# A change to a kernel

A Trainium2 kernel in raw Bass. Each change is traced through the code before it is run; then its result is given, and at the end why.

## The inputs

From the reference program:

~~~python
kernel_name = 'mk_adaln_ffn_d2_seqx_r8_a4c9dd'
~~~

The reference program's inputs, by name, type and shape:

~~~text
x: float32 [128, 32, 512]
itok_B_78_3631: int32 [128]
itok_B_3_7: int32 [128]
L0_cond_log_dt: float32 [32]
L0_cond_C: float32 [32, 64, 2]
L0_cond_log_A_real: float32 [32, 64]
L0_cond_A_imag: float32 [32, 64]
L0_cond_D: float32 [32]
L0_ffn_base_w: float32 [512, 512]
L0_ffn_base_b: float32 [512]
L0_ffn_A: float32 [64, 512]
L0_ffn_B: float32 [16, 512, 64]
L0_ffn_router_w: float32 [16, 512]
L1_cond_weight: float32 [8, 512, 512]
L1_ffn_weight: float32 [512, 512]
L1_ffn_bias: float32 [512]
L1_ffn_centroids: float32 [64, 512]
L1_ffn_assignments: int32 [512]
~~~

## The kernel

This version passes the check below. Parts that the changes do not touch are left out, as marked.

~~~python
import math
from contextlib import ExitStack
import concourse.bass as bass
from concourse import mybir
P = 128
B, H, L = 128, 32, 512
LB = L // P
NM = 64
E, R = 16, 64
AR = R + E
IDS = 8
C = 64
GH = 4
NG = H // GH
XB = 3
TB = 4
NT = B // TB + IDS - 1
TD = 6
TK = 3
NTD = 40
NS = -(-NT // TD)
PAIRS = NT // 3
XR = 6
DR = 4
RB = 6
FA, FB = 16, 32
# ... lines 27 to 30 left out
DOTS = 6
NWT = LB + 1
PREP = [("expert", e) for e in range(E)] + [("ffn", k) for k in range(LB)] + [("centroids", 0)]
HW = L // 2 + AR // 2
# ... lines 35 to 42 left out
PTS = 6
NMERGE = LB * IDS
ORDER = (4, 5, 6, 7, 0, 1, 2, 3)
MERGE_BATCH = [2, 3, 5, 6, 8, 9] + list(range(11, 17))
NM2 = len(MERGE_BATCH)
# ... lines 48 to 50 left out
KEPT = 12
NP = NT - KEPT
SHRINK = 24
# ... lines 54 to 73 left out
def build(nc, x, lengths, adapter_ids, log_dt, ssm_c, log_a_real, a_imag, ssm_d, base_w, base_b,
          lora_a, lora_b, router_w, cond_w, ffn_w, ffn_bias, centroids, assignments, out):
    ctx = ExitStack()
    def sem(name):
        return ctx.enter_context(nc.semaphore(name))
    def alloc(stack, name, shape, dt=F32):
        return stack.enter_context(nc.sbuf_tensor(name, shape, dt))
    k_dram = nc.dram_tensor("k_rev", (2, H, KPITCH), F32, kind="Internal").ap()
    x1_dram = nc.dram_tensor("x1_base_sorted", (B * H, L), F32, kind="Internal").ap()
    d_dram = nc.dram_tensor("expert_deltas_sorted", (D_ROWS, L), F32, kind="Internal").ap()
    x1_tile = nc.dram_tensor("x1_by_tile", (NT, P, L), F32, kind="Internal").ap()
# ... lines 85 to 95 stand in the diff
        scratch = ExitStack()
        flat = alloc(scratch, "setup", [P, 8 * 1024])
        scratch.close()
        bw = alloc(l0, "lora_b_hi_over_lo", [P, E, L], F32R)
        sk = [alloc(l0, f"hankel_{n}", [P, 2, L], F32R) for n in range(GH)]
        before_u = ExitStack()
        w_rev = alloc(before_u, "base_w_reversed", [P, LB, L])
        before_u.close()
        uT = [[alloc(l0, f"uT_{m}_{n}", [P, LB, B], F32R) for m in ("hi", "lo")] for n in range(2)]
        before_y = ExitStack()
        ctb = [alloc(before_y, f"merged_cT_{n}", [C, L])[:, :] for n in range(2)]
        before_y.close()
        yT = [[alloc(l0, f"yT_{m}_{n}", [P, LB, B], F32R) for m in ("hi", "lo")] for n in range(2)]
# ... lines 109 to 225 left out
        oh_at = carve(IDS)
# ... lines 227 to 237 left out
        l0.close()
        l1 = ExitStack()
        unmerged = ExitStack()
        mw_f32 = [alloc(unmerged, f"merged_w_{n}_place", [P, IDS, LB, L]) for n in ("hi", "lo")]
# ... lines 242 to 252 stand in the diff
        alloc(raws, "ffn_w_here", [P, 2 * LB * L])
        raw_b = alloc(raws, "cond_w_raw_2", [P, LB, L])
        alloc(raws, "two_rows_here", [P, 2 * L])
        cent_raw = wide[0:C, :]
        raws.close()
        raw = [w_id[:, :, :], raw_a[:, :, :], raw_b[:, :, :], raw_late[:, :, :], mw_f32[0][:, 6, :, :], raw_a[:, :, :]]
        raw += [mw_f32[1][:, e, :, :] for e in (6, 7)]
        merged_all = ExitStack()
        kept = [alloc(merged_all, f"dense_kept_{n}", [P, L]) for n in range(4)]
        alloc(merged_all, "x1_rows_here", [P, LB, L])
        kept += [alloc(merged_all, f"dense_kept_{n}", [P, L]) for n in range(4, KEPT)]
        merged_all.close()
        fold = ExitStack()
        w_sp = [[alloc(fold, f"cond_w_{m}_{n}", [P, LB, P], F32R) for m in ("hi", "lo")] for n in range(2)]
        x_ring = alloc(fold, "x1_rows", [P, LB, L])
        f_w = [alloc(fold, f"ffn_wT_{n}", [P, LB, L], F32R) for n in ("hi", "lo")]
        xts = [[alloc(fold, f"x1T_{m}_{n}", [P, LB, P], F32R) for m in ("hi", "lo")] for n in range(2)]
        rows2 = alloc(fold, "two_rows", [P, 2, L])
        dots = alloc(fold, "dots", [P, TD, C])
        dexp = alloc(fold, "dots_exp", [P, TD, C])
        hits = dexp
        hitmax = alloc(fold, "hit_any_of_step", [P, TD, C])
        hitany = alloc(fold, "hit_any", [P, C])
        dmax = alloc(fold, "dots_max", [P, TD])
        dsum = alloc(fold, "dots_sum", [P, TD])
        dthr = alloc(fold, "dots_threshold", [P, TD])
        query = alloc(fold, "query_sel", [P, NTD])
        ones = alloc(fold, "ones", [P, P])
        csel = alloc(fold, "cluster_sel", [C, P])
        cidx = alloc(fold, "cluster_index", [C, 1])
        onehot = wide[0:C, :]
        after_centroids = ExitStack()
        b1_bc = alloc(after_centroids, "ffn_bias_bc", [P, L])
# ... lines 286 to 288 left out
        rows = [w_id[:, n, :] for n in range(2, LB)] + [rows2[:, n, :] for n in range(2)]
        rows += [x_ring[:, n, :] for n in (LB - 1, 0)]
        rows_kept = [x_ring[:, n, :] for n in (1, 2)]
        rowsel = w_id[:, 1, :]
        w_flat = w_id[:, :, :].rearrange("p a l -> p (a l)")
        w_blk = [w_flat[:, L * n:L * n + L].rearrange("p (a k) -> p a k", a=LB) for n in range(2)]
        last = ORDER[-1]
        xr = [x_ring[:, n, :] for n in range(LB)] + [mw_f32[0][:, last, n, :] for n in range(2)]
        dr = [rows2[:, :, :], w_id[:, 2:4, :]] + [mw_f32[1][:, last, 2 * n:2 * n + 2, :] for n in range(2)]
# ... lines 298 to 300 left out
        gh = [xts[n][0][:, :, :].rearrange("p k b -> p (k b)") for n in range(2)]
        gl = [xts[n][1][:, :, :].rearrange("p k b -> p (k b)") for n in range(2)]
        l1.close()
        def bank(name):
            return ctx.enter_context(nc.psum_tensor(name, [P, 512], F32))
        accp = [ctx.enter_context(nc.psum_tensor(f"acc{j}", [P, 2, 512], F32)) for j in range(GH // 2)]
# ... lines 307 to 313 stand in the diff
        s_bl = sem("lora_b_loaded")
        s_cst = sem("pool_constants_ready")
        s_id = sem("ident_ready")
        s_pool = sem("pool_chain")
        s_dve = sem("dve_setup_chain")
        s_dn = sem("dve_layer1_chain")
# ... lines 320 to 381 left out
        cw_lo = sem("cond_w_lo")
        m_ps = sem("merged_in_psum")
        m_hi = sem("merged_hi")
        m_lo = sem("merged_lo")
# ... lines 386 to 388 left out
        mc_hi = sem("merged_c_hi")
        mc_ev = sem("merged_c_ready")
        s_l1c = sem("layer1_consts")
        s_xr = [sem(f"base_rows_loaded_{n}") for n in range(XR)]
# ... lines 393 to 401 stand in the diff
        dt_sh = sem("dots_shifted_ready")
        dt_exp = sem("dots_exp_ready")
        cnt_ps = sem("hit_counts_in_psum")
        cs_rdy = sem("cluster_sel_ready")
# ... lines 406 to 416 stand in the diff
        s_kout = sem("kept_out_stored")
        s_out = [sem(f"out_stored_{n}") for n in range(RB)]
        block = ctx.enter_context(nc.Block())
        def weight_out(k, part):
            if k < LB:
                return wa[part][:, k, :, 0:L // 2]
            return wa[part][:, :, :, L // 2:HW]
        def weight_bank(k):
            return acc[k] if k < GH else wb[1]
        def weight_in_psum(k, cols):
            src = weight_bank(k)[:, 0:cols]
            if k < LB:
                return src.rearrange("p (h c) -> p h c", h=2)
            return src.rearrange("p (k h c) -> p k h c", k=LB, h=2)
        def prep_lows(t):
            return sum(kind != "centroids" for kind, n in PREP[:t])
        def x_buf(t):
            return t % XR if t < SHRINK else t % LB
# ... lines 435 to 442 left out
        def merge_bank(m):
            return bb[m % 2][:, :] if m < NM2 else acc[m % LB]
# ... lines 445 to 454 left out
        def merges_at(t):
            return [m for m in range(NM2, NMERGE) if MERGE_TURN[m] == t]
        class Chain:
            def __init__(self, eng, s, base=0):
                self.eng, self.s, self.base, self.n = eng, s, base, 0
                self.others = {}
            def after(self, ins, other=None):
                if other is not None:
                    self.others[other.name] = self.others.get(other.name, 0) + 1
                    ins.then_inc(other, 1)
                    self.eng.wait_ge(other, self.others[other.name])
                    return
                self.n += 1
                ins.then_inc(self.s, 1)
                self.eng.wait_ge(self.s, self.base + self.n)
# ... lines 470 to 473 left out
        def load_hankel(sp, g, i):
            src = hankel[:, :, bass.ds(GH * g + i, 1), :].rearrange("p s h l -> p s (h l)")
            sp.dma_start(sk[i][:, :, :].bitcast(F32), src).then_inc(s_sk[i], 16)
# ... lines 477 to 484 left out
        def _(sp):
            sp.dma_start(c_raw, ssm_c).then_inc(s_par, 16)
            sp.dma_start(modes[:, 0, :], twice(log_a_real)).then_inc(s_par, 16)
            sp.dma_start(len_i, bass.AP(lengths.tensor, 0, [[0, P], [1, B]])).then_inc(s_db, 16)
            sp.dma_start(ids_ri, bass.AP(adapter_ids.tensor, 0, [[0, P], [1, B]])).then_inc(s_db, 16)
            sp.dma_start(ids_ci, adapter_ids.rearrange("(b a) -> b a", a=1)).then_inc(s_db, 16)
# ... lines 491 to 646 left out
        def _(pool):
# ... lines 648 to 711 left out
            pool.wait_ge(s_db, 80)
# ... lines 713 to 715 left out
            def y_low(h):
                pool.wait_ge(y_hi, h + 1)
                g.tensor_tensor(yT[h % 2][1][:, :, :], y32[h % 2][:, :, :], yT[h % 2][0][:, :, :].bitcast(F32),
                                ALU.subtract).then_inc(y_lo, 1)
# ... lines 720 to 764 left out
            for m, (n, at) in enumerate(FILLS):
                g.indirect_dma_start(rec_dram.rearrange("(t n) c -> t (n c)", n=n),
                                     bass.IndirectOffsetOnAxis(ap=f_row[:, m:m + 1], axis=0),
                                     pad[:, at:at + n, :].rearrange("p j c -> p (j c)"), None,
                                     bounds_check=last_fill[n], oob_is_err=False).then_inc(s_fill, 16)
            store_x1(NG - 1)
            for s in range(SLOTS):
                b, j = s // SB, s % SB
                pool.wait_ge(d_ev, s + 1)
                to_row = pt[b % PTS][:, j, R:REC].bitcast(U32)
                g.indirect_dma_start(d_dram, bass.IndirectOffsetOnAxis(ap=to_row, axis=0), dl[s % DL],
                                     None, bounds_check=last_d, oob_is_err=True).then_inc(s_add[s % DL], 16)
            pool.wait_ge(t_rdy, 5)
# ... lines 778 to 783 stand in the diff
                pool.wait_ge(s_xr[x_buf(t)], 16 * turns(x_buf, t))
                pool.wait_ge(s_dr[d_buf(t)], 16 * turns(d_buf, t))
                chain.after(g.tensor_tensor(x, x, d[:, 0, :], ALU.add))
                g.tensor_tensor(x, x, d[:, 1, :], ALU.add).then_inc(x1_sum, 1)
            out_rows = out.rearrange("b h l -> (b h) l")
            def store_out(t, src, s):
                g.indirect_dma_start(out_rows, bass.IndirectOffsetOnAxis(ap=slot_row[:, t:t + 1], axis=0),
                                     src, None, bounds_check=last_row, oob_is_err=False).then_inc(s, 16)
            def finish(i):
                n = i % RB
                pool.wait_ge(ft_sel, i + 1)
                pool.wait_ge(s_rl[n], 16 * (i // RB + 1))
                g.tensor_tensor(outt[n][:, :], outt[n][:, :], rows[n], ALU.add).then_inc(o_rdy, 1)
                pool.wait_ge(o_rdy, i + 1)
                store_out(i, outt[n][:, :], s_out[n])
            for i in range(NP):
                finish(i)
                if i % 2 and i // 2 < KEPT:
                    pool.wait_ge(k_rdy, i // 2 + 1)
                    store_out(NP + i // 2, kept[i // 2][:, :], s_kout)
        @block.scalar
        def _(act):
            a = nc.scalar
            act.dma_start(dt_bc, bass.AP(log_dt.tensor, 0, [[0, P], [1, H]])).then_inc(s_par, 16)
# ... lines 808 to 811 left out
            for q in (0, 2):
                a.activation(par[:, q, :], bb[1][:, 0:H], ACT.Exp).then_inc(s_dt, 1)
# ... lines 814 to 827 left out
            for n in range(4):
                a.activation(w_rev[:, n, :].rearrange("p (k q) -> p k q", q=P),
                             w_id[:, n, :].rearrange("p (k q) -> p k q", q=P)[:, :, ::-1], ACT.Copy).then_inc(s_rev, 1)
            a.activation(ar_rev.rearrange("p (k q) -> p k q", q=P),
                         ar_raw.rearrange("p (k q) -> p k q", q=P)[:, :, ::-1], ACT.Copy).then_inc(s_rev, 1)
            def weight_high(k):
                act.wait_ge(s_wps, k + 1)
                cols = LB * AR if k == NWT - 1 else L
                a.activation(weight_out(k, 0), weight_in_psum(k, cols), ACT.Copy).then_inc(s_whi, 1)
            for k in range(NWT):
                weight_high(k)
            for n in range(2):
                act.wait_ge(s_kps, n + 1)
                a.activation(k_split[0][:, H // 2 * n:H // 2 * n + H // 2, :],
                             bb[n][0:FA, :].rearrange("a (h b) -> a h b", b=FB), ACT.Copy).then_inc(s_khi, 1)
            def u_high(h):
# ... lines 844 to 846 left out
                a.activation(uT[h % 2][0][:, :, :], wb[0][:, :], ACT.Copy).then_inc(u_hi, 1)
            def y_high(h):
# ... lines 849 to 851 left out
                a.activation(yT[h % 2][0][:, :, :], y32[h % 2][:, :, :], ACT.Copy).then_inc(y_hi, 1)
            def ar_evac(h):
# ... lines 854 to 857 left out
                a.activation(ar[gr % 2][:, i, :].rearrange("p (m c) -> p m c", m=2), accp[h % 2][:, :, L // 2:HW],
                             ACT.Copy).then_inc(ar_ev, 1)
            def prepare_high(t):
# ... lines 861 to 870 left out
                a.activation(o, bb[1][0:o.shape[0], 0:o.shape[1]], ACT.Copy).then_inc(pr_hi, 1)
# ... lines 872 to 889 left out
            def centroids_copy(e):
# ... lines 891 to 893 left out
                a.activation(ctb[e % 2], centroid_bank(e), ACT.Copy).then_inc(ct_ev, 1)
# ... lines 895 to 898 left out
            def split_high(m):
                act.wait_ge(s_raw[m % 2], 16 * (m // 2 + 2))
                if m >= 2:
                    act.wait_ge(m_ps, m - 1)
                a.activation(w_sp[m % 2][0][:, :, :], w_blk[m % 2], ACT.Copy).then_inc(cw_hi, 1)
            def merged_high(m):
                act.wait_ge(m_ps, m + 1)
                e, k = merged(m)
                if m == NMERGE - 2:
                    act.wait_ge(xd_ps, SHRINK)
                    for t in (SHRINK - 2, SHRINK - 1):
                        act.wait_ge(s_xst[x_buf(t)], 16 * turns(x_buf, t))
                a.activation(mw[0][:, e, k, :], merge_bank(m), ACT.Copy).then_inc(m_hi, 1)
            def gated_high(b):
# ... lines 913 to 915 left out
                for half in (slice(0, R), slice(R, P)):
                    a.activation(gh[b % 2][half, :], wb[b % 2][0:R, :], ACT.Copy).then_inc(gh_rdy, 1)
# ... lines 918 to 932 left out
            for b in range(NBATCH):
# ... lines 934 to 938 left out
                if b in MERGE_BATCH:
                    m = MERGE_BATCH.index(b)
                    merged_high(m)
                    split_high(m + 2)
                if b in MC_BATCH:
                    centroids_copy(MC_BATCH[b])
                    centroids_high(MC_BATCH[b])
                if b + 4 < NBATCH:
                    if b >= 2:
# ... lines 948 to 988 stand in the diff
                                            S[x0] if isinstance(x0, str) else x0,
                                            S[x1] if isinstance(x1, str) else x1, op))
            def ts(o, x0, s0, s1, op0, op1):
                chain.after(v.tensor_scalar(S[o] if isinstance(o, str) else o,
# ... lines 993 to 997 left out
            chain.after(v.tensor_copy(aim, bb[0][:, 0:H]))
            dve.wait_ge(s_dt, 1)
            tt("th", aim, "dt", ALU.mult)
            ts("tu", "th", 1.0 / (2.0 * math.pi), None, ALU.mult, ALU.bypass)
            ts("tr", "tu", MAGIC, MAGIC, ALU.add, ALU.subtract)
            v.tensor_tensor(S["t0"], S["tu"], S["tr"], ALU.subtract).then_inc(s_t0, 1)
# ... lines 1004 to 1012 left out
            v.scalar_tensor_tensor(v_ph, v_tmp, MAGIC, v_ph, ALU.subtract, ALU.subtract).then_inc(s_fr, 1)
# ... lines 1014 to 1020 left out
            v.tensor_tensor(a_ph, a_ph, a_tmp, ALU.subtract).then_inc(s_fr, 1)
# ... lines 1022 to 1056 left out
            def weight_low(k, cols):
                dve.wait_ge(s_whi, k + 1)
                v.tensor_tensor(weight_out(k, 1), weight_in_psum(k, cols), weight_out(k, 0).bitcast(F32),
                                ALU.subtract).then_inc(s_wlo, 1)
# ... lines 1061 to 1164 left out
            ch = chain
# ... lines 1166 to 1256 left out
            st = ch
# ... lines 1258 to 1285 left out
            def centroids_low(e):
                dve.wait_ge(mc_hi, e + 1)
                v.tensor_tensor(mc[:, e, :, C:2 * C], bb[1][:, 0:LB * C].rearrange("p (k c) -> p k c", k=LB),
                                mc[:, e, :, 0:C].bitcast(F32), ALU.subtract).then_inc(mc_ev, 1)
            centroids_low(0)
            dve.wait_ge(tb_ps, 1)
            v.tensor_copy(page_row[:, :], wb[0][0:1, 0:P]).then_inc(tb_rdy, 1)
            v.tensor_copy(exp_row[:, :], wb[0][0:1, P:2 * P]).then_inc(tb_rdy, 1)
# ... lines 1294 to 1299 left out
            def delta_out(s):
# ... lines 1301 to 1304 left out
                v.tensor_tensor(dl[s % DL], acc[j], b0_bc[:, :], ALU.add).then_inc(d_ev, 1)
            def split_low(m):
                dve.wait_ge(cw_hi, m + 1)
                v.tensor_tensor(w_sp[m % 2][1][:, :, :], w_blk[m % 2], w_sp[m % 2][0][:, :, :].bitcast(F32),
                                ALU.subtract).then_inc(cw_lo, 1)
            def merged_low(m):
                dve.wait_ge(m_hi, m + 1)
                e, k = merged(m)
                if m == NMERGE - LB:
                    dve.wait_ge(x1_sum, SHRINK)
                v.tensor_tensor(mw[1][:, e, k, :], merge_bank(m), mw[0][:, e, k, :].bitcast(F32), ALU.subtract
                                ).then_inc(m_lo, 1)
# ... lines 1317 to 1321 left out
            for b in range(NBATCH):
# ... lines 1323 to 1327 left out
                for j in range(SB):
                    delta_out(SB * b + j)
                    if b in MERGE_BATCH and j == 0:
                        merged_low(MERGE_BATCH.index(b))
                    if b in MERGE_BATCH and j == 1:
# ... lines 1333 to 1453 stand in the diff
            pe.wait_ge(s_id, 1)
            pe.wait_ge(s_stk, 1)
            nc.tensor.transpose(bb[1][:, 0:H], modes[:, 0, :], ident[0:H, 0:H])
            for n, q in enumerate((1, 2, 3, 2)):
                last = nc.tensor.transpose(bb[0][:, H * n:H * n + H], modes[:, q, :], ident[0:H, 0:H])
            last.then_inc(s_parP, 1)
            def weight(k):
                bank = weight_bank(k)
                if k < LB:
                    pe.wait_ge(s_rev, 4)
                    src = [(w_rev[:, a, P * k:P * k + P], P * a) for a in range(4)]
                else:
                    pe.wait_ge(s_rev, 5)
                    src = [(ar_rev[:, P * a:P * a + P], AR * a) for a in range(LB)]
                for s, at in src:
                    rows, cols = s.shape[0], s.shape[1]
                    last = nc.tensor.transpose(bank[0:cols, at:at + rows], s, ident[0:rows, 0:rows])
                last.then_inc(s_wps, 1)
# ... lines 1472 to 1474 left out
            for n in range(2):
                mm(bb[n][0:FA, :], d_at, d_row[:, L * n:L * n + L], start=True, stop=False)
                for h in range(H // 2 * n, H // 2 * n + H // 2):
                    last = mm(bb[n][0:FA, FB * (h % 16):FB * (h % 16) + FB], a_ph[:, 0, h, :], v_ph[:, h, :],
                              start=False, stop=h % 16 == 15)
                last.then_inc(s_kps, 1)
            def u_transpose(h):
# ... lines 1482 to 1485 left out
                for k in range(LB):
                    last = nc.tensor.transpose(wb[0][:, P * k:P * k + P], xg[gr % XB][:, i, P * k:P * k + P],
                                               ident[:, :])
                last.then_inc(u_ps, 1)
            def y_conv(h):
# ... lines 1491 to 1495 left out
                for d in range(LB):
                    cols = slice(L - P * (d + 1), L - P * d)
                    for a, b in ((0, 0), (0, 1), (1, 0)):
                        last = mm(wb[1][:, P * d:L], sk[i][:, a, cols],
                                  uT[h % 2][b][:, 0:LB - d, :].rearrange("p k b -> p (k b)"),
                                  start=(d == 0 and a == 0 and b == 0), stop=(d == LB - 1 and a == 1))
                last.then_inc(y_ps, 1)
            def prepare(t):
# ... lines 1504 to 1507 left out
                if kind == "expert":
                    pe.wait_ge(s_bl, 64)
                    for a in range(4):
                        last = nc.tensor.transpose(bb[1][0:R, P * a:P * a + P], b_raw[:, a, n, :], ident[:, :])
                elif kind == "ffn":
                    pe.wait_ge(s_fwl, 32)
                    for a in range(4):
                        last = nc.tensor.transpose(bb[1][:, P * a:P * a + P], w_id[:, a, P * n:P * n + P], ident[:, :])
                else:
                    for a in range(LB):
                        last = nc.tensor.transpose(bb[1][:, C * a:C * a + C], cent_raw[:, P * a:P * a + P],
                                                   ident[0:C, 0:C])
                last.then_inc(pr_ps, 1)
            def places(gr):
# ... lines 1522 to 1526 left out
                for i in range(GH):
                    n = GH - i
                    last = mm(bb[0][:, E * (i + 1):(GH + 1) * E].rearrange("p (o e) -> p o e", o=n), ones_b[:, :],
                              rcomb[:, i:i + 1, :].broadcast_to([P, n, E]), start=False, stop=(i == GH - 1))
                last.then_inc(pf_ps, 1)
            def base(h):
# ... lines 1533 to 1535 left out
                for a, b in ((0, 0), (0, 1), (1, 0)):
                    for k in range(LB):
                        for m in range(2):
                            last = mm(accp[h % 2][:, m, 0:HW], yT[h % 2][a][:, k, :], wa[b][:, k, m, :],
                                      start=(a == b == k == 0), stop=(a == 1 and k == LB - 1))
                last.then_inc(b_done, 1)
            def sort_tables():
# ... lines 1543 to 1546 left out
                for k, at in ((0, 64), (1, 128)):
                    for q in range(TB):
                        last = mm(bb[0][0:1, at:at + NTD], first_of[:, k:k + 1], match[:, q, :],
                                  start=(q == 0), stop=(q == TB - 1))
                last.then_inc(t_tab, 1)
# ... lines 1552 to 1570 left out
            def centroids(e, waits=0):
# ... lines 1572 to 1579 left out
                if waits:
                    pe.wait_ge(m_lo, waits)
                for o in range(LB):
                    last = mm(centroid_bank(e), f_c[:, o, :], raw[e][:, o, :], start=(o == 0), stop=(o == LB - 1))
                last.then_inc(ct_mm, 1)
            def centroids_back(e):
                pe.wait_ge(ct_ev, e + 1)
                if e:
                    pe.wait_ge(mc_ev, e)
                for k in range(LB):
                    last = mm(bb[1][:, C * k:C * k + C], ctb[e % 2][:, P * k:P * k + P], ident[0:C, 0:C],
                              start=True, stop=True)
                last.then_inc(mc_ps, 1)
            def slot_rows():
                pe.wait_ge(tb_ev, 1)
                mm(wb[0][0:1, 0:P], s_tab[:, 0:1], ident[:, :], start=True, stop=True)
                mm(wb[0][0:1, P:2 * P], s_tab[:, 1:2], ident[:, :], start=True, stop=True).then_inc(tb_ps, 1)
# ... lines 1597 to 1600 left out
            for e in range(1, MC_FIRST):
                centroids(e)
                if e > 1:
                    centroids_back(e - 1)
# ... lines 1605 to 1622 stand in the diff
                    pe.wait_ge(gl_rdy, b - 1)
                for j in range(SB):
                    last = nc.tensor.transpose(wb[b % 2][0:R, P * j:P * j + P], pt[b % PTS][:, j, 0:R], ident[:, :])
                last.then_inc(tp_ps, 1)
            def experts_of(b):
                return [pe.value_load(exp_row[0:1, s:s + 1], min_val=0, max_val=E - 1)
                        for s in range(SB * b, SB * b + SB)]
            def experts(b, numbers):
# ... lines 1631 to 1634 left out
                for j, e in enumerate(numbers):
# ... lines 1636 to 1643 left out
            numbers = experts_of(0)
            transpose_gated(0)
            for b in range(NBATCH):
# ... lines 1647 to 1649 left out
                if b in MERGE_BATCH:
                    merge(MERGE_BATCH.index(b), mc_before(b))
# ... lines 1652 to 1654 left out
                experts(b, numbers)
# ... lines 1656 to 1658 left out
                    coming = experts_of(b + 1)
                numbers = coming
            def transpose_rows(src, bank):
                for k in range(LB):
# ... lines 1663 to 1683 stand in the diff
                        last = mm(bank[:, at:at + cols], xts[t % 2][a][:, k, :],
                                  mc[:, bass.ds(ad, 1), k, 0:cols].rearrange("p e f -> p (e f)"),
                                  start=(a == k == 0), stop=(a == 1 and k == LB - 1))
# ... lines 1687 to 1747 stand in the diff
_OUTS = [((B, H, L), "float32")]
def kernel(**inputs):
    import numpy as _np
    import concourse.bacc as _bacc
# ... lines 1752 to 1766 left out
~~~

## The check

Each version is built for the chip and then run in the instruction-level simulator with its race detector on. The run must end, and the outputs must be finite and agree with the reference within bounds. A version can fail by a data race, a semaphore race, a deadlock, NaN or inf, wrong values, a read of memory that it has not written, or a refusal by the build. The simulator fills memory that was never written with NaN and refuses most reads of bytes that still belong to an earlier tile. The race detector takes semaphore waits and drains, with what follows from them, as order. Queue order serves between TensorE's matmuls and transposes, except in the row-tile case below; on another engine it does not order a compute instruction's write after an earlier compute instruction's read, whatever the distance. It also counts as data races, when nothing orders them, two engines on one PSUM bank and 32-partition quadrant, reads included; two matmuls from different row tiles of one tiling mode into one bank and quadrant; and two Pool instructions in which different Q7 cores both read or both write the same 16 partitions, the cores being counted from each operand's start partition. A wait on an engine's compute instruction covers its earlier compute instructions. Most reads of SBUF or PSUM bytes last written under another tensor's name are refused, padding included.

## Change 1, to the kernel above

~~~diff
--- before.py
+++ after.py
@@ -85,11 +85,15 @@
     rec_dram = nc.dram_tensor("gated_by_expert", (REC_ROWS, REC), F32, kind="Internal").ap()
     with ctx:
         ident = alloc(ctx, "ident", [P, P])
+        ones_r = alloc(ctx, "ones_r", [P, P], F32R)
         tile_id = alloc(ctx, "tile_adapter", [1, NTD], I32)
         tile_src = alloc(ctx, "tile_of_part", [1, NTD], I32)
         sort_row = alloc(ctx, "sorted_row", [P, NG], U32)
         slot_off = alloc(ctx, "slot_threshold_added", [P, NTD])
         slot_row = alloc(ctx, "slot_out_row", [P, NTD], U32)
+        after_blocks = ExitStack()
+        bias_rows = alloc(after_blocks, "ffn_bias_hi_and_lo", [P, L], F32R)
+        after_blocks.close()
         w_id = alloc(ctx, "cond_w", [P, LB, L])
         wide = alloc(ctx, "centroids_then_assignments", [P, L])
         l0 = ExitStack()
@@ -242,11 +246,10 @@
         unmerged.close()
         mw = [alloc(l1, f"merged_w_{n}", [P, IDS, LB, L], F32R) for n in ("hi", "lo")]
         after_dots = ExitStack()
-        dense = [alloc(after_dots, f"dense_{n}", [P, L]) for n in range(2)]
         outt = [alloc(after_dots, f"out_tile_{n}", [P, L]) for n in range(RB)]
         after_dots.close()
         mc = alloc(l1, "merged_c", [P, IDS, LB, 2 * C], F32R)
-        assert (2 + RB) * L <= IDS * LB * 2 * C
+        assert RB * L <= IDS * LB * 2 * C
         raws = ExitStack()
         raw_late = alloc(raws, "cond_w_raw_3", [P, LB, L])
         raw_a = alloc(raws, "cond_w_raw_1", [P, LB, L])
@@ -307,7 +310,7 @@
         acc = [accp[i // 2][:, i % 2, :] for i in range(GH)]
         wb = [bank(f"work{i}") for i in range(2)]
         bb = [bank(f"bcast{i}") for i in range(2)]
-        db = acc + [t[:, :] for t in bb]
+        masked_kept, rowsel_ps = bb[0][:, :], bb[1][:, :]
         s_par = sem("params_loaded")
         s_db = sem("small_inputs_loaded")
         s_w0l = sem("base_w_a_router_loaded")
@@ -393,9 +396,9 @@
         s_dr = [sem(f"deltas_loaded_{n}") for n in range(DR)]
         x1_sum = sem("x1_rows_ready")
         s_xst = [sem(f"x1_tile_stored_{n}") for n in range(XR)]
-        xd_ps = sem("dots_x1T_in_psum")
-        xd_hi = sem("dots_x1T_hi")
-        xd_lo = sem("dots_x1T_lo")
+        xd_ps = sem("x1T_in_psum")
+        xd_hi = sem("x1T_hi")
+        xd_lo = sem("x1T_lo")
         dm_ps = sem("dots_in_psum")
         dt_half = sem("dots_halves_copied")
         dt_ev = sem("dots_evacuated")
@@ -406,11 +409,9 @@
         rs_ps = sem("row_sel_in_psum")
         s_rl = [sem(f"rows_loaded_{n}") for n in range(RB)]
         s_rk = [sem(f"rows_of_kept_loaded_{n}") for n in range(2)]
-        xe_ps = sem("x1T_in_psum")
-        xe_hi = sem("x1T_hi")
-        xe_lo = sem("x1T_lo")
         ft_ps = sem("dense_in_psum")
         ft_ev = sem("dense_evacuated")
+        br_rdy = sem("bias_rows_ready")
         ft_sel = sem("dense_selected")
         o_rdy = sem("out_tile_ready")
         k_rdy = sem("kept_out_tile_ready")
@@ -778,6 +779,7 @@
             pool.wait_ge(mc_ps, IDS)
             g.memset(hitmax[:, :, :], 0.0).then_inc(s_l1c, 1)
             g.memset(ones[:, :], 1.0).then_inc(s_l1c, 1)
+            g.memset(ones_r[:, :].bitcast(F32), 1.0).then_inc(s_l1c, 1)
             g.iota(cidx[:, :], [[0, 1]], base=0, channel_multiplier=1, **imprecise).then_inc(s_l1c, 1)
             for t in range(NT):
                 x, d = xr[x_buf(t)], dr[d_buf(t)]
@@ -948,41 +950,64 @@
                         for s in range(SB * (b - 2), SB * (b - 2) + SB):
                             act.wait_ge(s_add[s % DL], 16 * (s // DL + 1))
                     load_page(act, SB * (b + 4) + SB - 1)
-            def x_high(t, n, ps, hi):
-                act.wait_ge(ps, t + 1)
-                a.activation(xts[n][0][:, :, :], wb[n][:, :], ACT.Copy).then_inc(hi, 1)
+            def x_high(t):
+                act.wait_ge(xd_ps, t + 1)
+                a.activation(xts[t % 2][0][:, :, :], wb[t % 2][:, :], ACT.Copy).then_inc(xd_hi, 1)
             def dots_exp(st):
                 act.wait_ge(dt_sh, st + 1)
                 n = min(TD, NT - TD * st)
                 a.activation(dexp[:, 0:n, :], dots[:, 0:n, :], ACT.Exp, scale=10.0).then_inc(dt_exp, 1)
-            def merge_out(m):
-                merged_high(m)
+            def split_after(m):
                 if m + 2 < NMERGE:
                     split_high(m + 2)
+            def bias_high():
+                act.wait_ge(br_rdy, 1)
+                act.wait_ge(s_db, 112)
+                for part in (0, 32):
+                    a.activation(bias_rows[part:part + 1, :], b1_bc[part:part + 1, :], ACT.Copy).then_inc(br_rdy, 1)
+            def keep(k):
+                act.wait_ge(ft_ps, k + 1)
+                a.activation(kept[k][:, :], acc[k % LB], ACT.Copy).then_inc(ft_ev, 1)
             for m in merges_at(-1):
-                merge_out(m)
-            x_high(0, 0, xd_ps, xd_hi)
+                merged_high(m)
+                split_after(m)
+            x_high(0)
             for p in range(PAIRS):
                 t = 3 * p
-                x_high(t + 1, (t + 1) % 2, xd_ps, xd_hi)
-                for m in merges_at(t)[0:1]:
-                    merge_out(m)
-                x_high(t + 2, t % 2, xd_ps, xd_hi)
-                if t + 3 < NT:
-                    x_high(t + 3, (t + 3) % 2, xd_ps, xd_hi)
+                ms = merges_at(t)
+                x_high(t + 1)
+                if len(ms) > 1:
+                    merged_high(ms[0])
+                if t >= NP:
+                    keep(t - NP)
+                x_high(t + 2)
+                if len(ms) > 1:
+                    split_after(ms[0])
+                if t >= NP:
+                    keep(t + 1 - NP)
+                for m in ms[len(ms) > 1:]:
+                    merged_high(m)
+                    if m != ms[-1]:
+                        split_after(m)
+                x_high(t + 3)
                 if p and p % 2 == 0:
                     dots_exp(p // 2 - 1)
-                for m in merges_at(t)[1:]:
-                    merge_out(m)
+                if ms:
+                    split_after(ms[-1])
+                if t == SHRINK:
+                    bias_high()
+                if t >= NP and p < PAIRS - 1:
+                    keep(t + 2 - NP)
             dots_exp(NS - 1)
-            for i in range(NP):
-                x_high(i, i % 2, xe_ps, xe_hi)
+            x_high(NT + 1)
+            keep(KEPT - 1)
+            for i in range(2, NP):
+                x_high(NT + i)
         @block.vector
         def _(dve):
             v = nc.vector
             dve.sem_inc(dt_ev, 2)
             dve.sem_inc(xd_lo, 2)
-            dve.sem_inc(xe_lo, 2)
             chain = Chain(dve, s_dve)
             def tt(o, x0, x1, op):
                 chain.after(v.tensor_tensor(S.get(o, o) if isinstance(o, str) else o,
@@ -1333,121 +1358,130 @@
                         split_low(MERGE_BATCH.index(b) + 2)
                 if b in MC_BATCH:
                     centroids_low(MC_BATCH[b])
-            def x_low(t, n, hi, lo):
-                dve.wait_ge(hi, t + 1)
-                v.tensor_tensor(xts[n][1][:, :, :], wb[n][:, :].rearrange("p (k b) -> p k b", k=LB),
-                                xts[n][0][:, :, :].bitcast(F32), ALU.subtract).then_inc(lo, 1)
+            def x_low(t):
+                dve.wait_ge(xd_hi, t + 1)
+                v.tensor_tensor(xts[t % 2][1][:, :, :], wb[t % 2][:, :].rearrange("p (k b) -> p k b", k=LB),
+                                xts[t % 2][0][:, :, :].bitcast(F32), ALU.subtract).then_inc(xd_lo, 1)
+            def dots_evacuated(p):
+                dve.wait_ge(dm_ps, TK * p + TK)
+                if p % 2 == 0 and p:
+                    dve.wait_ge(dt_exp, p // 2)
+                to = dots[:, TK * (p % 2):TK * (p % 2) + TK, :]
+                halves = bb[p % 2][:, 0:2 * C * TK].rearrange("p (t m c) -> p t m c", t=TK, m=2)
+                v.tensor_copy(to, halves[:, :, 1, :]).then_inc(dt_half, 1)
+                dve.wait_ge(dt_half, p + 1)
+                v.tensor_tensor(to, to, halves[:, :, 0, :], ALU.add).then_inc(dt_ev, 1)
             def dots_part(st, part):
-                ch = Chain(dve, s_dn, DOTS * st + (0, 0, 1, 3, 5)[part])
+                ch = Chain(dve, s_dn, DOTS * st + (0, 1, 3, 4, 5)[part])
                 n = min(TD, NT - TD * st)
                 tiles = slice(TD * st, TD * st + n)
                 ts = slice(0, n)
                 def per_tile(t):
                     return t.rearrange("p (t o) -> p t o", o=1).broadcast_to([P, n, C])
                 if part == 0:
-                    dve.wait_ge(dm_ps, TD * st + n)
-                    halves = [(slice(TK * i, TK * i + TK), bb[i][:, 0:2 * C * TK]
-                               .rearrange("p (t m c) -> p t m c", t=TK, m=2)) for i in range(n // TK)]
-                    for tk, h in halves:
-                        v.tensor_copy(dots[:, tk, :], h[:, :, 1, :]).then_inc(dt_half, 1)
-                    dve.wait_ge(dt_half, 2 * st + n // TK)
-                    for tk, h in halves:
-                        v.tensor_tensor(dots[:, tk, :], dots[:, tk, :], h[:, :, 0, :], ALU.add).then_inc(dt_ev, 1)
-                elif part == 1:
                     dve.wait_ge(dt_ev, 2 + 2 * st + n // TK)
                     ch.after(v.reduce_max(dmax[:, ts], dots[:, ts, :], AX))
                     v.tensor_tensor(dots[:, ts, :], dots[:, ts, :], per_tile(dmax[:, ts]), ALU.subtract
                                     ).then_inc(dt_sh, 1)
-                elif part == 2:
+                elif part == 1:
                     dve.wait_ge(dt_exp, st + 1)
                     ch.after(v.reduce_sum(dsum[:, ts], dexp[:, ts, :], AX))
                     ch.after(v.scalar_tensor_tensor(dthr[:, ts], dsum[:, ts], 0.01, slot_off[:, tiles],
                                                     ALU.mult, ALU.add))
+                elif part == 2:
+                    ch.after(v.tensor_tensor(hits[:, ts, :], dexp[:, ts, :], per_tile(dthr[:, ts]), ALU.is_gt))
                 elif part == 3:
-                    ch.after(v.tensor_tensor(hits[:, ts, :], dexp[:, ts, :], per_tile(dthr[:, ts]), ALU.is_gt))
                     ch.after(v.reduce_max(query[:, tiles], hits[:, ts, :], AX))
                 else:
                     ch.after(v.tensor_tensor(hitmax[:, ts, :], hitmax[:, ts, :], hits[:, ts, :], ALU.max))
-            def merge_out(m):
-                merged_low(m)
+            def split_after(m):
                 if m + 2 < NMERGE:
                     split_low(m + 2)
-            def keep(k):
-                dve.wait_ge(ft_ps, k + 1)
-                v.tensor_tensor(kept[k][:, :], acc[k % LB], b1_bc[:, :], ALU.add).then_inc(ft_ev, 1)
+            def bias_zero():
+                dve.wait_ge(cw_lo, NMERGE)
+                v.memset(bias_rows[:, :].bitcast(F32), 0.0).then_inc(br_rdy, 1)
+            def bias_low():
+                dve.wait_ge(br_rdy, 3)
+                v.tensor_tensor(bias_rows[32:33, :], b1_bc[32:33, :], bias_rows[32:33, :].bitcast(F32), ALU.subtract
+                                ).then_inc(br_rdy, 1)
             for m in merges_at(-1):
-                merge_out(m)
-            x_low(0, 0, xd_hi, xd_lo)
+                merged_low(m)
+                split_after(m)
+            x_low(0)
             for p in range(PAIRS):
                 t = 3 * p
+                ms = merges_at(t)
+                st = (p - 1) // 2 - (p % 2)
+                if t == NP:
+                    bias_low()
+                x_low(t + 1)
+                if p > 2 and p % 2:
+                    dots_part(st, 1)
+                if p:
+                    dots_evacuated(p - 1)
+                if len(ms) > 1:
+                    merged_low(ms[0])
+                x_low(t + 2)
                 if p and p % 2 == 0:
-                    dots_part(p // 2 - 1, 0)
-                x_low(t + 1, (t + 1) % 2, xd_hi, xd_lo)
-                if t > NP:
-                    keep(t - 1 - NP)
-                for m in merges_at(t)[0:1]:
-                    merge_out(m)
-                if p and p % 2 == 0:
-                    dots_part(p // 2 - 1, 1)
+                    dots_part(st, 0)
                 if p > 2 and p % 2:
-                    dots_part(p // 2 - 1, 3)
-                x_low(t + 2, t % 2, xd_hi, xd_lo)
-                if t >= NP:
-                    keep(t - NP)
-                if t + 3 < NT:
-                    x_low(t + 3, (t + 3) % 2, xd_hi, xd_lo)
-                if t >= NP:
-                    keep(t + 1 - NP)
-                if p and p % 2 == 0:
-                    dots_part(p // 2 - 1, 2)
+                    dots_part(st, 2)
+                if len(ms) > 1:
+                    split_after(ms[0])
+                for m in ms[len(ms) > 1:]:
+                    merged_low(m)
+                    if m != ms[-1]:
+                        split_after(m)
+                x_low(t + 3)
                 if p > 2 and p % 2:
-                    dots_part(p // 2 - 1, 4)
-                for m in merges_at(t)[1:]:
-                    merge_out(m)
+                    dots_part(st, 3)
+                    dots_part(st, 4)
+                if ms:
+                    split_after(ms[-1])
+                if t == SHRINK:
+                    bias_zero()
                 if p == 2:
-                    dve.wait_ge(s_db, 112)
+                    dve.wait_ge(s_db, 128)
                     v.tensor_copy(onehot, onehot.bitcast(I32)).then_inc(cs_rdy, 1)
-                    dve.wait_ge(s_l1c, 3)
+                    dve.wait_ge(s_l1c, 4)
                     dve.wait_ge(cs_rdy, 1)
                     v.tensor_scalar(onehot, onehot, cidx[:, 0:1], None, ALU.is_equal).then_inc(cs_rdy, 1)
-            for part in (3, 4):
+            for part in (1, 2, 3, 4):
                 dots_part(NS - 2, part)
-            for part in (0, 1):
-                dots_part(NS - 1, part)
-            keep(KEPT - 1)
-            for part in (2, 3, 4):
+            dots_evacuated(PAIRS - 1)
+            for part in range(5):
                 dots_part(NS - 1, part)
             ch = Chain(dve, s_dn, DOTS * NS)
             ch.after(v.reduce_max(hitany[:, :], hitmax[:, :, :].rearrange("p t c -> p c t"), AX))
+            x_low(NT + 1)
             dve.wait_ge(cnt_ps, 1)
             v.tensor_scalar(csel[:, :], bb[0][0:C, 0:P], 0.5, None, ALU.is_gt).then_inc(cs_rdy, 1)
-            x_low(0, 0, xe_hi, xe_lo)
-            x_low(1, 1, xe_hi, xe_lo)
+            x_low(NT + 2)
             dve.wait_ge(rs_ps, 1)
             v.tensor_copy(rowsel[:, :], bb[1][:, :]).then_inc(cs_rdy, 1)
             dve.wait_ge(cs_rdy, 4)
             def select(i):
                 n = i % RB
                 dve.wait_ge(ft_ps, KEPT + i + 1)
-                if i < 2:
-                    dve.wait_ge(dm_ps, NT)
-                v.tensor_tensor(dense[i % 2][:, :], db[n][:, :], b1_bc[:, :], ALU.add).then_inc(ft_ev, 1)
-                dve.wait_ge(ft_ev, KEPT + i + 1)
                 if i >= RB:
                     dve.wait_ge(s_out[n], 16 * (i // RB))
-                v.scalar_tensor_tensor(outt[n][:, :], dense[i % 2][:, :], query[:, i:i + 1],
-                                       rowsel[:, :], ALU.mult, ALU.mult).then_inc(ft_sel, 1)
+                v.scalar_tensor_tensor(outt[n][:, :], acc[i % LB], query[:, i:i + 1], rowsel[:, :],
+                                       ALU.mult, ALU.mult).then_inc(ft_sel, 1)
             def out_of_kept(k):
-                chain.after(v.scalar_tensor_tensor(kept[k][:, :], kept[k][:, :], query[:, NP + k:NP + k + 1],
-                                                   rowsel[:, :], ALU.mult, ALU.mult))
+                if k == 0:
+                    dve.wait_ge(ft_ev, KEPT)
+                else:
+                    dve.wait_ge(k_rdy, k)
+                chain.after(v.scalar_tensor_tensor(masked_kept, kept[k][:, :], query[:, NP + k:NP + k + 1],
+                                                   rowsel_ps, ALU.mult, ALU.mult))
                 dve.wait_ge(s_rk[k % 2], 16 * (k // 2 + 1))
-                v.tensor_tensor(kept[k][:, :], kept[k][:, :], rows_kept[k % 2], ALU.add).then_inc(k_rdy, 1)
+                v.tensor_tensor(kept[k][:, :], masked_kept, rows_kept[k % 2], ALU.add).then_inc(k_rdy, 1)
             for i in range(NP):
-                if i and i + 1 < NP:
-                    x_low(i + 1, (i + 1) % 2, xe_hi, xe_lo)
-                select(i)
+                if i >= 2 and i + 1 < NP:
+                    x_low(NT + i + 1)
                 if i % 2 and i // 2 < KEPT:
                     out_of_kept(i // 2)
+                select(i)
         @block.tensor
         def _(pe):
             mm = nc.tensor.matmul
@@ -1605,18 +1639,22 @@
                 if e == 2:
                     slot_rows()
             centroids_back(MC_FIRST - 1)
+            def merge_pass(m, n, waits=0):
+                if n == 0:
+                    pe.wait_ge(cw_lo, m + 1)
+                    if waits:
+                        pe.wait_ge(mc_ev, waits)
+                    if m >= 2:
+                        pe.wait_ge(m_lo, m - 3 if m >= NM2 + LB else m - 1)
+                a, b = ((0, 0), (0, 1), (1, 0))[n]
+                for o in range(LB):
+                    last = mm(merge_bank(m), w_sp[m % 2][a][:, o, :], f_w[b][:, o, :],
+                              start=(n == 0 and o == 0), stop=(n == 2 and o == LB - 1))
+                if n == 2:
+                    last.then_inc(m_ps, 1)
             def merge(m, waits=0):
-                pe.wait_ge(cw_lo, m + 1)
-                if waits:
-                    pe.wait_ge(mc_ev, waits)
-                if m >= 2:
-                    pe.wait_ge(m_lo, m - 1)
-                steps = [(a, b, o) for a, b in ((0, 0), (0, 1), (1, 0)) for o in range(LB)]
-                for s in steps:
-                    a, b, o = s
-                    last = mm(merge_bank(m), w_sp[m % 2][a][:, o, :], f_w[b][:, o, :],
-                              start=s == steps[0], stop=s == steps[-1])
-                last.then_inc(m_ps, 1)
+                for n in range(3):
+                    merge_pass(m, n, waits)
             def transpose_gated(b):
                 pe.wait_ge(s_pt[b % PTS], 16 * SB * (b // PTS + 1))
                 if b >= 2:
@@ -1663,21 +1701,28 @@
                     last = nc.tensor.transpose(wb[bank][:, P * k:P * k + P], src[:, P * k:P * k + P], ident[:, :])
                 return last
             def transpose_x1(t):
-                pe.wait_ge(x1_sum, t + 1)
+                if t < NT:
+                    pe.wait_ge(x1_sum, t + 1)
+                    src = xr[x_buf(t)]
+                else:
+                    i = t - NT
+                    pe.wait_ge(s_rl[i % RB], 16 * (i // RB + 1))
+                    src = rows[i % RB]
                 if t == 0:
                     pe.wait_ge(gl_rdy, NBATCH)
                 pe.wait_ge(xd_lo, t + 1)
-                transpose_rows(xr[x_buf(t)], t % 2).then_inc(xd_ps, 1)
-            def dots_tile(t):
-                w = t % TD
+                transpose_rows(src, t % 2).then_inc(xd_ps, 1)
+            def adapter_of(t):
+                return pe.value_load(tile_id[0:1, t:t + 1], min_val=0, max_val=IDS - 1)
+            def dots_tile(t, ad):
+                p, w = t // TK, t % TK
                 pe.wait_ge(xd_lo, t + 3)
                 if t == 0:
                     pe.wait_ge(m_lo, NM2)
                     pe.wait_ge(mc_ev, IDS)
                 if w == 0:
-                    pe.wait_ge(dt_ev, 2 * (t // TD) + 2)
-                ad = pe.value_load(tile_id[0:1, t:t + 1], min_val=0, max_val=IDS - 1)
-                bank, at = bb[w // TK], 2 * C * (w % TK)
+                    pe.wait_ge(dt_ev, p + 1)
+                bank, at = bb[p % 2], 2 * C * w
                 for a in range(2):
                     cols = 2 * C if a == 0 else C
                     for k in range(LB):
@@ -1687,61 +1732,85 @@
                 last.then_inc(dm_ps, 1)
                 if t >= NP:
                     dense_kept(t, ad)
-            def dense_product(to, n, e):
-                steps = [(a, b, k) for a, b in ((0, 0), (0, 1), (1, 0)) for k in range(LB)]
-                for s in steps:
-                    a, b, k = s
-                    last = mm(to, xts[n][a][:, k, :], mw[b][:, bass.ds(e, 1), k, :].rearrange("p e f -> p (e f)"),
-                              start=s == steps[0], stop=s == steps[-1])
-                last.then_inc(ft_ps, 1)
+            def dense_pass(to, t, e, n):
+                a, b = ((0, 0), (0, 1), (1, 0))[n]
+                for k in range(LB):
+                    mm(to, xts[t % 2][a][:, k, :], mw[b][:, bass.ds(e, 1), k, :].rearrange("p e f -> p (e f)"),
+                       start=(n == 0 and k == 0), stop=False)
+                if n == 2:
+                    mm(to, ones_r[:, :], bias_rows[:, :], start=False, stop=True).then_inc(ft_ps, 1)
+            def dense_product(to, t, e):
+                for n in range(3):
+                    dense_pass(to, t, e, n)
             def dense_kept(t, e):
                 k = t - NP
                 if k == 0:
                     pe.wait_ge(m_lo, NMERGE)
+                    pe.wait_ge(s_l1c, 4)
+                    pe.wait_ge(br_rdy, 4)
                 if k >= LB:
                     pe.wait_ge(ft_ev, k - LB + 1)
-                dense_product(acc[k % LB], t % 2, e)
+                dense_product(acc[k % LB], t, e)
             pe.wait_ge(d_ev, SLOTS)
             for m in merges_at(-1):
                 merge(m)
+            numbers = {0: adapter_of(0)}
             transpose_x1(0)
+            def read_numbers(t):
+                for u in range(t + 1, t + 4):
+                    numbers[u] = adapter_of(u % NT)
             for p in range(PAIRS):
                 t = 3 * p
+                ms = merges_at(t)
                 transpose_x1(t + 1)
-                for m in merges_at(t)[0:1]:
+                if len(ms) > 1:
+                    merge(ms[0])
+                    read_numbers(t)
+                elif ms:
+                    merge_pass(ms[0], 0)
+                    merge_pass(ms[0], 1)
+                    read_numbers(t)
+                dots_tile(t, numbers.pop(t))
+                if not ms:
+                    read_numbers(t)
+                transpose_x1(t + 2)
+                for m in ms[1:-1]:
                     merge(m)
-                dots_tile(t)
-                transpose_x1(t + 2)
-                dots_tile(t + 1)
-                if t + 3 < NT:
-                    transpose_x1(t + 3)
-                for m in merges_at(t)[1:]:
-                    merge(m)
-                dots_tile(t + 2)
-            pe.wait_ge(s_rl[0], 16)
-            transpose_rows(rows[0], 0).then_inc(xe_ps, 1)
-            pe.wait_ge(s_dn, DOTS * NS + 1)
-            pe.wait_ge(s_l1c, 3)
-            mm(bb[0][0:C, 0:P], hitany[:, :], ones[:, :], start=True, stop=True).then_inc(cnt_ps, 1)
-            def dense_tile(i):
+                if len(ms) == 2:
+                    merge_pass(ms[1], 0)
+                dots_tile(t + 1, numbers.pop(t + 1))
+                if len(ms) == 2:
+                    merge_pass(ms[1], 1)
+                    merge_pass(ms[1], 2)
+                elif ms:
+                    if len(ms) > 2:
+                        merge_pass(ms[-1], 0)
+                        merge_pass(ms[-1], 1)
+                    merge_pass(ms[-1], 2)
+                transpose_x1(t + 3)
+                dots_tile(t + 2, numbers.pop(t + 2))
+            def dense_tile(i, e):
                 if i + 1 < NP:
-                    pe.wait_ge(xe_lo, i + 2)
-                    pe.wait_ge(s_rl[(i + 1) % RB], 16 * ((i + 1) // RB + 1))
-                    transpose_rows(rows[(i + 1) % RB], (i + 1) % 2).then_inc(xe_ps, 1)
-                pe.wait_ge(xe_lo, i + 3)
+                    transpose_x1(NT + i + 1)
+                pe.wait_ge(xd_lo, NT + i + 3)
                 if i < LB:
                     pe.wait_ge(ft_ev, KEPT - LB + i + 1)
-                elif i == LB:
-                    pe.wait_ge(cs_rdy, 4)
-                elif i >= RB:
-                    pe.wait_ge(ft_ev, KEPT + i - RB + 1)
-                e = pe.value_load(tile_id[0:1, i:i + 1], min_val=0, max_val=IDS - 1)
-                dense_product(db[i % RB][:, :], i % 2, e)
+                else:
+                    pe.wait_ge(ft_sel, i - LB + 1)
+                for n in range(3):
+                    dense_pass(acc[i % LB], NT + i, e, n)
+                    if i == 0 and n == 1:
+                        pe.wait_ge(s_dn, DOTS * NS + 1)
+                        pe.wait_ge(s_l1c, 4)
+                        mm(bb[0][0:C, 0:P], hitany[:, :], ones[:, :], start=True, stop=True).then_inc(cnt_ps, 1)
+                    if i == 1 and n == 0:
+                        pe.wait_ge(cs_rdy, 3)
+                        mm(bb[1][:, :], csel[:, :], onehot, start=True, stop=True).then_inc(rs_ps, 1)
+            e = numbers.pop(NT)
             for i in range(NP):
-                if i == 1:
-                    pe.wait_ge(cs_rdy, 3)
-                    mm(bb[1][:, :], csel[:, :], onehot, start=True, stop=True).then_inc(rs_ps, 1)
-                dense_tile(i)
+                dense_tile(i, e)
+                if i + 1 < NP:
+                    e = adapter_of(i + 1)
 _INS = ["x", "itok_B_78_3631", "itok_B_3_7", "L0_cond_log_dt", "L0_cond_C", "L0_cond_log_A_real", "L0_cond_A_imag",
         "L0_cond_D", "L0_ffn_base_w", "L0_ffn_base_b", "L0_ffn_A", "L0_ffn_B", "L0_ffn_router_w",
         "L1_cond_weight", "L1_ffn_weight", "L1_ffn_bias", "L1_ffn_centroids", "L1_ffn_assignments"]
~~~

### Trace

1. Hunks in order.
- Allocation: `ones_r` [P,P]; `bias_rows` shares the first L columns of `w_id`.
- `dense` goes, and `outt` starts at the base of `mc`.
- `db` goes; `masked_kept` = bb[0], `rowsel_ps` = bb[1].
- Semaphores xe_* go; `br_rdy` arrives.
- Pool: one more memset on `s_l1c`.
- ACT: `x_high` runs on to NT+i; `bias_high` and `keep` arrive.
- DVE: `dots_evacuated`, renumbered parts, bias zero and low, the `s_db` wait 112 -> 128, and a new select and out_of_kept.
- PE: `merge_pass`, `read_numbers`, bias matmul, dense tiles on acc[i % 4].

2. Numbers: NT = 32+7 = 39, PAIRS = 13, NP = 27, NS = 7, NMERGE = 32, NM2 = 12, DOTS = 6.

3. Does `bias_rows` clash with `w_id`? It covers w_id[:,0,:], which is w_blk[0]. `rowsel` is w_id 1, and `rows` and `dr` are w_id 2 and 3. The last reader of w_blk[0] is split 30. `dve.wait_ge(cw_lo, NMERGE)` comes before the memset, and each cw_lo follows its cw_hi, so both readers are finished. The memset writes all 128 rows under the new name. The wait sits on DVE itself, so split 31 (after merge 29) must be issued by t=24. MERGE_TURN is left out, so that one point stays open.

4. br_rdy: memset 1, ACT parts 2 and 3, `bias_low` waits for 3 and gives 4, and PE waits for 4 before dense_kept 0. Row 0 holds hi, row 32 holds b - hi, and the rest are 0. Ones times these rows gives the bias on every output row. Partitions 0 and 32 are legal starts, and both DVE inputs start at 32.

5. s_l1c: hitmax, ones, ones_r and iota make 4. DVE waits for 4, and PE waits for 4 in both places. The count agrees.

6. Chain bases: parts now emit 1,2,1,1,1, so the bases are 0,1,3,4,5 and the sum is 6. st at p=2 is 0; p=3 is 1-1=0; p=4 is 1; p=12 is 5. The tail does parts 1-4 of 5, then all of 6. The last count is 43, which is the `DOTS * NS + 1` that PE awaits.

7. dots banks: dots_tile with w=0 waits dt_ev p+1. Evacuation p-2 brings it to 2+(p-1) = p+1, so the bank is free. In `dots_evacuated(2)` the wait is dt_exp 1, given by ACT in pair 2. Evacuation 12 waits dt_exp 6, which ACT gives at p=12 after DVE's part 0 of step 5. Part 0 of step 6 waits dt_ev 2+12+1 = 15 = 2+13. No cycle here.

8. Can exp overwrite hits? exp(st) waits dt_sh st+1, raised by part 0 of st. That part follows part 4 of st-1 on DVE, and a wait on it covers earlier DVE work.

9. Transposes: transpose_x1(t+2) waits xd_lo t+3, so x_low(t) is done; it follows dots_tile(t) on PE, so x_high may overwrite xts. At t=36 transpose 39 reads rows[0] after s_rl[0]. The SP loads and their waits are left out. `numbers` at t=36 holds 37, 38 and 39, the last read from tile_id[0], and `numbers.pop(NT)` takes it.

10. Merges: for m >= 16 the wait is m_lo m-3, so merge m-4, the last user of acc[m%4], has been read. A single merge runs passes 0 and 1, dots t, transpose t+2, dots t+1, then pass 2. ACT reaches merged_high only after x_high(t+2), matching PE. With two, merged_high(ms[0]) stands after x_high(t+1), again matching. If merge 30 is first at t=21, its xd_ps 24 needs transpose 23, which needs x_low(21), done a turn earlier. w_sp is rewritten only after m_ps m-1.

11. Kept tiles: kept 0-3 lie on w_sp and 4-11 on f_w. PE waited for m_lo 32 before the first dense product, so ACT's write behind ft_ps is ordered. ft_ev counts 12 keeps; dense tile i<4 waits 9+i, which covers keep 8+i on acc[i].

12. The tail: dense_tile(0) waits xd_lo 42 = 2+40 tiles, that is tile 39. x_low(40) comes before the DVE cnt_ps wait, and cnt_ps comes from dense_tile(0). In dense_tile(1), cs_rdy 3 comes from csel before x_low(41). dense_tile(4) waits ft_sel 1, reached after rs_ps from dense_tile(1). No cycle.

13. PSUM operands: out_of_kept reads kept (SBUF) and rowsel_ps (PSUM), one PSUM input, and writes fp32 to bb[0]. csel was read from bb[0] earlier, and cs_rdy 4 covers it. The next use waits k_rdy k. `outt` over `mc` is written after ft_ps 13, past every dots matmul.

14. s_db: what can bring it to 128? The printed SP lines give three increments of 16, Pool waits for 80 (five loads), and the rest are in left-out lines, which the change does not alter. The passing code read the assignments straight after `dve.wait_ge(s_db, 112)`. It also read b1_bc in `keep` with no other wait, so both loads lie among the first seven, 7*16 = 112.

15. Could an eighth load exist? If it were in flight beside the seventh, 112 could be filled by parts of both, since each SDMA engine posts its own +1 (the Trainium skill, DMA: Bandwidth & Descriptors), and the passing wait would be ambiguous. If it carried b1_bc, `keep` would have raced. The new ACT line `act.wait_ge(s_db, 112)`, which guards b1_bc, also treats 112 as full. No hunk adds an s_db increment. So the semaphore very probably stops at 112.

16. Following that: DVE at p == 2 (t=6), after x_low(9), waits for 128 for ever. x_low(10) never runs, so xd_lo stays at 12. PE transposes tile 10 (xd_lo 11 suffices) and does dots_tile 9, which needs 12. transpose_x1(11) waits xd_lo 12 and passes; dots_tile(10) waits xd_lo 13 and stops. ACT and Pool stop behind it.

17. Weighing: the bias rows, chain counts, bank reuse and tail order close on printed lines. MERGE_TURN and the space for 512 B of ones_r remain open. The fault to expect is the wait for 128 on a semaphore that the loads raise only to 112, on every schedule. The forecast is a hang in pair 2 of layer 1, with the left-out SP loads as the remaining doubt.

Verdict before the run: it deadlocks (chance of passing: 17 in 100).

### Result

The version deadlocked.

~~~text
DeadlockException: Deadlock detected!
simulate(): machine quiescent with 8 timeline(s) still parked — deadlock:
  Core 0: DVE is stuck at I-5633 (TensorCopy, kernel.py:1445): small_inputs_loaded (Sem101) is 112 and must be >= 128. Everything found on this core that adds to it has run; SP I-1217 (DMACopy, kernel.py:601) is the last in program order.
  Core 0: PL is stuck at I-2762 (EventSemaphore, just before kernel.py:788): base_rows_loaded_0 (Sem204) is 48 and must be >= 64. SP I-1539 (DMACopy, kernel.py:577) would add 16, but comes 4 instructions after I-1527, where SP is stuck; 4 more instructions would add to it.
  Core 0: PE is stuck at I-14628 (FusedRegOps, just before kernel.py:1729): x1T_lo (Sem223) is 12 and must be >= 13. DVE I-5638 (TensorTensor, kernel.py:1363) would add 1, but comes 3 instructions after I-5633, where DVE is stuck; 55 more instructions would add to it.
  Core 0: SP is stuck at I-1527 (TensorLoad, kernel.py:576): x1T_in_psum (Sem221) is 12 and must be >= 13. PE I-10456 (Matmult, kernel.py:1701) would add 1, but comes 24 instructions after I-14628, where PE is stuck; 53 more instructions would add to it.
  Core 0: ACT is stuck at I-4014 (Activation, kernel.py:913): merged_in_psum (Sem195) is 23 and must be >= 24. PE I-10450 (Matmult, kernel.py:1651) would add 1, but comes 19 instructions after I-14628, where PE is stuck; 8 more instructions would add to it.
~~~

## Trying a fix

Steps 14 to 16 found this fault: DVE's TensorCopy waits for small_inputs_loaded (`s_db`) >= 128, while every increment has run and left it at 112. PE's x1T_lo 12 against 13 follows from it. The repair puts back 112, the full count, which ACT's `bias_high` already awaits.

~~~diff
--- before.py
+++ after.py
@@ -1442,5 +1442,5 @@
                     bias_zero()
                 if p == 2:
-                    dve.wait_ge(s_db, 128)
+                    dve.wait_ge(s_db, 112)
                     v.tensor_copy(onehot, onehot.bitcast(I32)).then_inc(cs_rdy, 1)
                     dve.wait_ge(s_l1c, 4)
~~~

With 112 the wait before the `onehot` copy is met by the seven loads, and it covers all of them, so the assignments have landed. DVE then goes on to `x_low(10)` and PE to dots tile 10. No count or space changes. The risk is a second fault that the hang hid, in the merge turns, the kept tiles or the tail; steps 6 to 13 found those closed on the printed lines. Chance of passing: 88 in 100.

The patched version passed the check.

The run confirms that 112 is enough for DVE, and the simulator found no second fault behind the hang; the patched version was not run on a chip. The patch cures the fault and gives up no part of the change or overlap. No other printed `s_db` wait needs mending. The forecast's "found those closed on the printed lines" claims too much: step 9 left the SP loads open, and step 10 rested on the left-out MERGE_TURN.

## Why change 1 failed

The deciding rule is plain counting: a wait above the sum of all increments is never met. The code gives the wait and the message gives the sum. Before the change the threshold on this line equalled that sum, so the wait could be met and also covered every load on the semaphore. A chip would hang too, because no instruction adds the missing 16 (not run on a chip).

The trace in hindsight. The forecast of a hang was right. Steps 14 to 16 decided it: no hunk adds to `s_db`, and the earlier code took 112 as complete. Steps 14 and 15 inferred the total from the old waits because most loads are left out; the message settles it. Steps 3 and 10 rested on the unseen MERGE_TURN and step 9 on the unseen SP loads. The failing run stops before it reaches most of those places; the patched version keeps those lines, and the simulator accepted them.

To carry over. When a change raises a wait's threshold on a load semaphore, look for the added increment that belongs to it; if no hunk adds one and the old threshold already covered the data, count the total before accepting the new number.
